# A change to a kernel

A Trainium2 kernel in raw Bass for eight cores. Each change is traced through the code before it is run; then its result is given, and at the end why.

## The inputs

From the reference program:

~~~python
kernel_name = 'mk_recurrent_d1_jaxref_1024_9f5075'
def setup_inputs(seed: int = 0):
    np.random.seed(seed)
    _w = jnp.asarray
    def _L0_attn_setup():
        import jax, jax.numpy as jnp
        import numpy as np
        DECAY_MIN = 0.9
        DECAY_MAX = 0.999
        def _reference_tuple_inner(x, Wq, Wk, Wv, Wo, bo, Wg, bg, decay_param):
            B, L, D = x.shape
            M = Wq.shape[1]
            decay = DECAY_MIN + jax.nn.sigmoid(decay_param) * (DECAY_MAX - DECAY_MIN)
            q = x @ Wq
            k = x @ Wk
            v = x @ Wv
            gates = jax.nn.sigmoid(x @ Wg + bg)[..., 0]
            S0 = jnp.zeros((B, M, M), x.dtype)
            def scan_fn(S, inp):
                q_t, k_t, v_t, g_t = inp
                gk = k_t * g_t[:, None]
                gv = v_t * g_t[:, None]
                S = decay * S + gk[:, :, None] * gv[:, None, :]
                out_t = jnp.einsum('bd,bde->be', q_t, S)
                return (S, out_t)
            S_final, outs = jax.lax.scan(scan_fn, S0, (q.transpose(1, 0, 2), k.transpose(1, 0, 2), v.transpose(1, 0, 2), gates.T))
            outs = outs.transpose(1, 0, 2)
            y = outs @ Wo + bo
            return (y, S_final)
        key = jax.random.key(seed)
        ks = jax.random.split(key, 6)
        B, L, D, M = (8, 4096, 1024, 64)
        s = 0.02
        return {'x': jax.random.normal(ks[0], (B, L, D), jnp.float32), 'Wq': jax.random.normal(ks[1], (D, M), jnp.float32) * s, 'Wk': jax.random.normal(ks[2], (D, M), jnp.float32) * s, 'Wv': jax.random.normal(ks[3], (D, M), jnp.float32) * s, 'Wo': jax.random.normal(ks[4], (M, D), jnp.float32) * s, 'bo': jnp.zeros((D,), jnp.float32), 'Wg': jax.random.normal(ks[5], (D, 1), jnp.float32) * s, 'bg': jnp.zeros((1,), jnp.float32), 'decay_param': jnp.full((1,), 0.5, jnp.float32)}
    _L0_attn_in = _L0_attn_setup()
    def _L0_ffn_setup():
        import jax, jax.numpy as jnp
        import numpy as np
        DIM = 1024
        HIDDEN = 3072
        SCALE = 1.0 / 127.0
        def _dequant(w_int, dtype):
            return w_int.astype(dtype) * jnp.asarray(SCALE, dtype)
        key = jax.random.key(seed)
        k_x, k_g, k_u, k_d = jax.random.split(key, 4)
        x = jax.random.normal(k_x, (4, 2048, DIM), dtype=jnp.float32)
        w_gate = jax.random.randint(k_g, (HIDDEN, DIM), -127, 128, dtype=jnp.int32)
        w_up = jax.random.randint(k_u, (HIDDEN, DIM), -127, 128, dtype=jnp.int32)
        w_down = jax.random.randint(k_d, (DIM, HIDDEN), -127, 128, dtype=jnp.int32)
        return {'x': x, 'w_gate': w_gate, 'w_up': w_up, 'w_down': w_down}
    _L0_ffn_in = _L0_ffn_setup()
    _d = {
        "L0_attn_x": _L0_attn_in["x"],
        "L0_attn_Wq": _L0_attn_in["Wq"],
        "L0_attn_Wk": _L0_attn_in["Wk"],
        "L0_attn_Wv": _L0_attn_in["Wv"],
        "L0_attn_Wo": _L0_attn_in["Wo"],
        "L0_attn_bo": _L0_attn_in["bo"],
        "L0_attn_Wg": _L0_attn_in["Wg"],
        "L0_attn_bg": _L0_attn_in["bg"],
        "L0_attn_decay_param": _L0_attn_in["decay_param"],
        "L0_ffn_w_gate": _L0_ffn_in["w_gate"],
        "L0_ffn_w_up": _L0_ffn_in["w_up"],
        "L0_ffn_w_down": _L0_ffn_in["w_down"],
    }
    _x0 = _d["L0_attn_x"]
    _d["L0_attn_x"] = jax.random.normal(jax.random.fold_in(jax.random.key(seed), 1), (4, 4096, 1024), dtype=_x0.dtype)
    del _x0
    return _d
~~~

## The kernel

This version passes the check below. Parts that the changes do not touch are left out, as marked.

~~~python
import numpy as np
import ml_dtypes
from contextlib import ExitStack
import concourse.bass as bass
import concourse.mybir as mybir
from concourse.bass_utils import run_bass_kernel_spmd
F32 = mybir.dt.float32
F16 = mybir.dt.float16
BF16 = mybir.dt.bfloat16
I32 = mybir.dt.int32
AF = mybir.ActivationFunctionType
OP = mybir.AluOpType
D = 1024
M = 64
H = 3072
N = 2048
NH = N // 2
NCH = N // 128
HCH = NCH // 2
NDC = D // 128
# ... lines 21 to 36 stand in the diff
              ("stats", 2), ("norm", 1), ("tr", 0), ("wa_load", 0),
# ... lines 38 to 109 stand in the diff
            order.append(("final_1", 7 + i))
        order += [("down_1", 8 + i), ("final_0", 8 + i)]
    order.append(("final_1", 15))
    return order
def build_nc():
    nc = bass.Bass("TRN2", target_bir_lowering=False)
    xpfm = nc.dram_tensor("xpfm", [8, 128, NDC * 256], F32, kind="ExternalInput").ap()
    xtm = nc.dram_tensor("xtm", [N, D], F32, kind="ExternalInput").ap()
# ... lines 118 to 122 left out
    out = nc.dram_tensor("out", [N, D], F32, kind="ExternalOutput").ap()
    order = stage_order()
    with ExitStack() as stack:
        E_ = stack.enter_context
        sb = lambda name, shape, dt: E_(nc.sbuf_tensor(name, shape, dt))
        xnT = sb("xnT", [128, NDC * NH], F16)
        wd = sb("wd", [128, NHC * 1024], BF16)
        hT = sb("hT", [128, NHC * NH], BF16)
# ... lines 131 to 138 stand in the diff
        kvs = sb("kvs", [128, HCH * 128], BF16)
# ... lines 140 to 150 stand in the diff
        cwn = sb("cwn", [128, 129], F32)
        bst = [sb(f"bst{i}", [128, 12], F32) for i in range(2)]
        mv = sb("mv", [128, 2 * NCH], F32)
        ve = sb("ve", [128, NCH], F32)
        rs = sb("rs", [128, NCH], F32)
        nb = sb("nb", [128, NCH], F32)
        su = sb("su", [128, 2 * NCH], F32)
        zo = sb("zo", [128, NCH], F32)
        zp = sb("zp", [128, NCH], F32)
        t16 = [sb(f"t16_{i}", [128, NCH], F32) for i in range(6)]
        g8 = sb("g8", [128, NCH], F32)
        gw8 = sb("gw8", [128, NCH], F32)
        gd8 = sb("gd8", [128, NCH], F32)
        e8 = [sb(f"e8_{i}", [128, HCH], F32) for i in range(3)]
        econst = sb("econst", [128, 1], F32)
        mhalf = sb("mhalf", [128, 1], F32)
# ... lines 167 to 177 stand in the diff
        ld_wo = sem("ld_wo")
        ld_x = [sem(f"ld_x{i}") for i in range(NXS)]
        ld_xp = [sem(f"ld_xp{i}") for i in range(2)]
        ld_gate = [sem(f"ld_gate{i}") for i in range(NGU)]
        ld_up = [sem(f"ld_up{i}") for i in range(NGU)]
# ... lines 183 to 188 left out
        pe_qkT = sem("pe_qkT")
        pe_px = sem("pe_px")
        pe_S0 = sem("pe_S0")
        pe_score = sem("pe_score")
# ... lines 193 to 198 stand in the diff
        act_xnT = sem("act_xnT")
# ... lines 200 to 205 stand in the diff
        dve_cw = sem("dve_cw")
        dve_bst = sem("dve_bst")
        dve_mv = sem("dve_mv")
        dve_ve = sem("dve_ve")
# ... lines 210 to 217 left out
        dve_pstep = sem("dve_pstep")
        dve_pve = sem("dve_pve")
        dve_pzn = sem("dve_pzn")
        dve_kvp = sem("dve_kvp")
# ... lines 222 to 227 stand in the diff
        pool_dec = sem("pool_dec")
        pool_pw = sem("pool_pw")
        pool_rs = sem("pool_rs")
# ... lines 231 to 235 left out
        def xnT_done(i):
            if xnT_by_act(i):
                return act_xnT, sum(xnT_by_act(j) for j in range(i + 1))
            return dve_xnT, sum(not xnT_by_act(j) for j in range(i + 1))
        def read_out(stage, i):
            if stage == "tr":
                return xnT_done(i)
            sem_of = {"cw": dve_cw, "kvg": dve_kvg, "qkT": act_qkT, "px": dve_px, "S0": dve_S0,
                      "score": dve_mask, "recur": dve_state}
            return sem_of[stage], i + 1
        side_bank, side_free, at = {}, {}, [None, None]
        for n, unit in enumerate(u for u in order if u[0] in SIDE and not (u[0] == "tr" and u[1] < 4)):
# ... lines 248 to 250 left out
            at[n % 2] = unit
        for i in range(4):
            side_bank["tr", i] = bank[2 + i]
        def gu_loads(idx):
            return 16 * (idx // NGU + 1)
        def hcols(hc, n0, n):
            return slice(hc * NH + n0, hc * NH + n0 + n)
# ... lines 258 to 323 stand in the diff
            pe.wait_ge(ld_const, 16)
            for stage, i in order:
                ps = side_bank.get((stage, i))
                if (stage, i) in side_free:
                    pe.wait_ge(*side_free[stage, i])
                if stage == "tr":
                    pe.wait_ge(act_norm, i + 1)
                    for dc in range(NDC):
                        mm = pe.transpose(out=ps.bitcast(F16)[:, dc * 128:(dc + 1) * 128],
                                          in_=xnt[i % 2][:, dc * 128:(dc + 1) * 128],
                                          identity=id16)
                    mm.then_inc(pe_tr, 1)
                elif stage == "cw":
                    pe.wait_ge(ld_wa, 16)
                    for dc in range(NDC):
                        mm = pe.matmul(out=ps[:, 0:129], lhsT=mean_w,
                                       rhs=wa[:, dc * WC:dc * WC + 129],
                                       start=(dc == 0), stop=(dc == NDC - 1))
                    mm.then_inc(pe_cw, 1)
                elif stage == "kvg":
                    pe.wait_ge(*xnT_done(i))
                    for dc in range(NDC):
                        c0 = dc * NH + (i % 8) * 128
                        mm = pe.matmul(out=ps[:, 0:WC], lhsT=xnT[:, c0:c0 + 128],
                                       rhs=wa[:, dc * WC:(dc + 1) * WC],
                                       start=(dc == 0), stop=(dc == NDC - 1))
                    mm.then_inc(pe_kvg, 1)
                elif stage == "qkT":
                    c = i % 8
                    pe.wait_ge(dve_kvg, i + 1)
                    pe.transpose(out=ps.bitcast(BF16)[0:M, 0:128], in_=qtk[:, c * 64:(c + 1) * 64],
                                 identity=idb)
                    pe.transpose(out=ps.bitcast(BF16)[0:M, 128:256],
# ... lines 357 to 375 stand in the diff
                elif stage == "S0":
                    pe.wait_ge(dve_kvp, 1)
                    for cc in range(NCH):
                        mm = pe.matmul(out=ps[0:M, 0:M], lhsT=kvp[:, cc * 128:cc * 128 + 64],
                                       rhs=kvp[:, cc * 128 + 64:(cc + 1) * 128],
                                       start=(cc == 0), stop=(cc == NCH - 1))
                    mm.then_inc(pe_S0, 1)
# ... lines 383 to 388 left out
                elif stage == "recur":
# ... lines 390 to 397 left out
                    v_c = kvs[:, c * 128 + 64:(c + 1) * 128]
                    pe.matmul(out=ps[0:M, 0:128], lhsT=v_c, rhs=pt[i % 2][:], start=True, stop=False)
                    pe.matmul(out=ps[0:M, 0:128], lhsT=S_bf[i % 2][:],
# ... lines 401 to 414 stand in the diff
            for stage, i in order:
                ps = side_bank.get((stage, i))
                if stage == "stats":
                    v.wait_ge(ld_x[i % NXS], 16 * (i // NXS + 1))
                    v.bn_stats(out=bst[i % 2][:, 0:6], in_=xs[i % NXS][:, 0:512])
                    v.bn_stats(out=bst[i % 2][:, 6:12],
                               in_=xs[i % NXS][:, 512:1024]).then_inc(dve_bst, 1)
# ... lines 422 to 424 left out
                    v.tensor_scalar(out=ve[:, i:i + 1], in0=mv[:, 2 * i + 1:2 * i + 2], scalar1=EPS,
                                    scalar2=None, op0=OP.add).then_inc(dve_ve, 1)
                elif stage == "norm":
                    v.wait_ge(pool_rs, i + 1)
                    v.scalar_tensor_tensor(out=nb[:, i:i + 1], in0=mv[:, 2 * i:2 * i + 1], scalar=-1.0,
                                           in1=rs[:, i:i + 1], op0=OP.mult,
                                           op1=OP.mult).then_inc(dve_nb, 1)
                elif stage == "tr" and not xnT_by_act(i):
                    v.wait_ge(pe_tr, i + 1)
                    v.tensor_copy(out=bass.AP(xnT, (i % 8) * 128, [[NDC * NH, 128], [NH, NDC], [1, 128]]),
                                  in_=ps.bitcast(F16)[:]).then_inc(dve_xnT, 1)
                elif stage == "decay_1":
                    v.wait_ge(pool_dec, 1)
                    v.tensor_scalar(out=dtmp[1][:], in0=dtmp[0][:], scalar1=1.0, scalar2=None,
                                    op0=OP.add).then_inc(dve_dcy, 1)
# ... lines 440 to 442 left out
                    v.tensor_scalar(out=dcy[:], in0=dtmp[2][:], scalar1=DECAY_MAX - DECAY_MIN,
                                    scalar2=DECAY_MIN, op0=OP.mult,
                                    op1=OP.add).then_inc(dve_dcy, 1)
# ... lines 446 to 509 left out
                elif stage == "px_gates_1":
                    v.wait_ge(pool_prs, 1)
                    v.tensor_tensor(out=t16[3][:], in0=zp[:], in1=t16[2][:],
                                    op=OP.mult).then_inc(dve_pstep, 1)
                    v.wait_ge(dve_pstep, 4)
                    v.tensor_scalar(out=t16[0][:], in0=t16[3][:], scalar1=bgb, scalar2=None,
                                    op0=OP.add).then_inc(dve_pzn, 1)
                elif stage == "px_gates_2":
                    v.wait_ge(pool_pe, 1)
                    v.wait_ge(pool_pw, 2)
                    v.tensor_scalar(out=t16[5][:], in0=t16[4][:], scalar1=1.0, scalar2=None,
                                    op0=OP.add).then_inc(dve_pstep, 1)
# ... lines 522 to 524 left out
                    v.tensor_tensor(out=t16[0][:], in0=t16[3][:], in1=t16[2][:],
                                    op=OP.mult).then_inc(dve_pstep, 1)
                    v.wait_ge(dve_pstep, 7)
                    v.tensor_tensor(out=t16[1][:], in0=t16[0][:], in1=t16[0][:],
                                    op=OP.mult).then_inc(dve_pstep, 1)
                    v.wait_ge(dve_pstep, 8)
                    v.tensor_tensor(out=t16[5][:], in0=t16[1][:], in1=pw[:, 4:4 + NCH],
                                    op=OP.mult).then_inc(dve_pstep, 1)
                    v.wait_ge(dve_pstep, 9)
                    v_all = bass.AP(kvp, 64, [[NCH * 128, 128], [128, NCH], [1, 64]])
                    v.tensor_tensor(out=v_all, in0=v_all,
                                    in1=bass.AP(t16[5], 0, [[NCH, 128], [1, NCH], [0, 64]]),
                                    op=OP.mult).then_inc(dve_kvp, 1)
                elif stage == "S0":
                    v.wait_ge(pe_S0, 1)
                    v.tensor_copy(out=S_bf[0][:], in_=ps[0:M, 0:M]).then_inc(dve_S0, 1)
                elif stage == "mask":
                    v.wait_ge(pe_score, i + 1)
                    v.scalar_tensor_tensor(out=pt[i % 2][:], in0=side_bank["score", i][:, 0:128],
                                           scalar=gd8[:, i:i + 1], in1=tril,
# ... lines 545 to 562 stand in the diff
                    v.wait_ge(act_final, 2 * i + dh + 1)
                    if dh == 0:
                        v.wait_ge(pe_wo, i + 1)
                        v.wait_ge(ld_res[i % 2], 16 * (i // 2 + 1))
                    v.tensor_tensor(out=gf[:, cols], in0=gf[:, cols], in1=bank[4 + dh][:],
                                    op=OP.mult).then_inc(dve_sg, 1)
                    v.wait_ge(dve_sg, 2 * i + dh + 1)
                    v.tensor_tensor(out=xr[i % 2][:, cols], in0=gf[:, cols],
                                    in1=xr[i % 2][:, cols], op=OP.add).then_inc(dve_res, 1)
        @block.scalar
        def _(s):
# ... lines 574 to 576 left out
            for stage, i in order:
                ps = side_bank.get((stage, i))
                if stage == "norm":
# ... lines 580 to 582 left out
                    s.activation(out=xnt[i % 2][:], in_=xs[i % NXS][:], func=AF.Identity,
                                 scale=rs[:, i:i + 1], bias=nb[:, i:i + 1]).then_inc(act_norm, 1)
                elif stage == "tr" and xnT_by_act(i):
                    s.wait_ge(pe_tr, i + 1)
                    s.activation(out=bass.AP(xnT, (i % 8) * 128, [[NDC * NH, 128], [NH, NDC], [1, 128]]),
                                 in_=ps.bitcast(F16)[:], func=AF.Copy).then_inc(act_xnT, 1)
                elif stage == "qkT":
                    c = i % 8
                    s.wait_ge(pe_qkT, i + 1)
# ... lines 592 to 607 stand in the diff
                    if i >= 1:
                        s.wait_ge(dve_res, 2 * i + dh - 1)
                    s.activation(out=gf[:, dh * 512:(dh + 1) * 512],
                                 in_=bank[2 * (i % 2) + dh][:], func=AF.Silu,
                                 scale=QS).then_inc(act_final, 1)
        @block.gpsimd
        def _(g):
            def load_gu(idx):
                buf, hc = gu[idx % NGU], idx % NHC
                g.dma_start(out=buf[:, 0:1024],
                            in_=wgu[hc][:, 0:1024]).then_inc(ld_gate[idx % NGU], 16)
                g.dma_start(out=buf[:, 1024:2048],
                            in_=wgu[hc][:, 1024:2048]).then_inc(ld_up[idx % NGU], 16)
            for stage, i in order:
# ... lines 622 to 625 left out
                elif stage == "decay_0":
                    g.wait_ge(ld_const, 16)
                    g.wait_ge(dve_const, 1)
                    g.tensor_tensor(out=dtmp[0][:], in0=econst[:], in1=decb,
                                    op=OP.pow).then_inc(pool_dec, 1)
                elif stage == "decay_1":
                    g.wait_ge(dve_dcy, 3)
                    g.tensor_tensor(out=pw[:, 0:4], in0=bass.AP(dcy, 0, [[1, 128], [0, 4]]),
                                    in1=pexp[:, 0:4], op=OP.pow).then_inc(pool_pw, 1)
                elif stage == "decay_2":
                    g.tensor_tensor(out=pw[:, 4:4 + NCH], in0=bass.AP(dcy, 0, [[1, 128], [0, NCH]]),
                                    in1=pexp[:, 4:4 + NCH], op=OP.pow).then_inc(pool_pw, 1)
                elif stage == "stats":
                    g.wait_ge(dve_ve, i + 1)
                    g.tensor_tensor(out=rs[:, i:i + 1], in0=ve[:, i:i + 1], in1=mhalf[:],
                                    op=OP.pow).then_inc(pool_rs, 1)
                elif stage == "gates_0":
                    g.wait_ge(dve_zn, i + 1)
                    g.tensor_tensor(out=e8[1][:], in0=bass.AP(econst, 0, [[1, 128], [0, HCH]]),
                                    in1=e8[0][:], op=OP.pow).then_inc(pool_e, 1)
                elif stage == "px_gates_0":
                    g.wait_ge(dve_pve, 1)
                    g.tensor_tensor(out=t16[2][:], in0=t16[1][:],
                                    in1=bass.AP(mhalf, 0, [[1, 128], [0, NCH]]),
                                    op=OP.pow).then_inc(pool_prs, 1)
                elif stage == "px_gates_1":
                    g.wait_ge(dve_pzn, 1)
                    g.tensor_tensor(out=t16[4][:], in0=bass.AP(econst, 0, [[1, 128], [0, NCH]]),
                                    in1=t16[0][:], op=OP.pow).then_inc(pool_pe, 1)
# ... lines 655 to 680 stand in the diff
                                in_=xtm[i * 128:(i + 1) * 128, :]).then_inc(ld_res[i % 2], 16)
                elif stage == "final_1":
                    y.wait_ge(dve_res, 2 * i + 2)
                    y.dma_start(out=out[i * 128:(i + 1) * 128, :],
                                in_=xr[i % 2][:]).then_inc(st_out[i % 2], 16)
# ... lines 686 to 695 left out
def make_in_maps(L0_attn_x, L0_attn_Wq, L0_attn_Wk, L0_attn_Wv, L0_attn_Wo,
# ... lines 697 to 734 left out
    for c in range(NCH):
        cexp[:, 4 + c] = N - 1 - 128 * c - p
    cst[:, 260 + NCH] = dp[0]
    cst[:, 261 + NCH] = bg[0]
    in_maps = []
    for core in range(8):
        b, hf = core // 2, core % 2
# ... lines 742 to 748 stand in the diff
        in_maps.append({
            "xpfm": xp, "xtm": xs, "wall": wall_t, "wob": wob_c,
            "wgu": wgu_c, "wdt": wdt_c, "cst": cst,
# ... lines 752 to 763 left out
    for core in range(8):
# ... lines 765 to 767 left out
~~~

## The check

Each version is built for the chip and then run in the instruction-level simulator with its race detector on. The run must end, and the outputs must be finite and agree with the reference within bounds. A version can fail by a data race, a semaphore race, a deadlock, NaN or inf, wrong values, a read of memory that it has not written, or a refusal by the build. The simulator fills memory that was never written with NaN and refuses most reads of bytes that still belong to an earlier tile. The race detector takes semaphore waits and drains, with what follows from them, as order. Queue order serves between TensorE's matmuls and transposes, except in the row-tile case below; on another engine it does not order a compute instruction's write after an earlier compute instruction's read, whatever the distance. It also counts as data races, when nothing orders them, two engines on one PSUM bank and 32-partition quadrant, reads included; two matmuls from different row tiles of one tiling mode into one bank and quadrant; and two Pool instructions in which different Q7 cores both read or both write the same 16 partitions, the cores being counted from each operand's start partition. A wait on an engine's compute instruction covers its earlier compute instructions. Most reads of SBUF or PSUM bytes last written under another tensor's name are refused, padding included.

## Change 1, to the kernel above

~~~diff
--- before.py
+++ after.py
@@ -21,16 +21,14 @@
 NHC = H // 128
 WC = 194
 NXS = 4
-NGU = 4
+NGU = 5
+NPAIR = NHC // 2
 NCST = 64 + 192 + 4 + NCH + 2
 QS = float(np.float32(1.0 / 127.0))
 EPS = 1e-5
 DECAY_MIN, DECAY_MAX = 0.9, 0.999
 SIDE = ("tr", "cw", "kvg", "qkT", "px", "S0", "score", "recur")
-HALF_0 = ([(0, 0), (1, 0), (0, 1), (1, 1)]
-          + [(hc, nh) for hc in range(2, NHC) for nh in range(2)])
-HALF_1 = [(hc, nh) for hc in range(NHC) for nh in range(2)]
-FFN = HALF_0 + HALF_1
+PLAIN = [(0, 0), (1, 0), (0, 1), (1, 1)]
 def stage_order():
     order = [("x_load", i) for i in range(NXS)]
     order += [("decay_0", 0), ("stats", 0), ("stats", 1), ("norm", 0), ("gu_load", 0),
@@ -38,72 +36,64 @@
               ("stats", 3), ("norm", 2), ("gu_load", 1), ("tr", 1), ("norm", 3),
               ("tr", 2), ("tr", 3), ("decay_1", 0)]
     order += [("x_load", i) for i in range(4, 8)]
-    head = {0: [("stats", 4), ("norm", 4), ("stats", 5), ("h", 0), ("norm", 5)],
-            1: [("tr", 4), ("kvg", 0), ("stats", 6), ("norm", 6), ("h", 1), ("gu_load", 2),
-                ("tr", 5), ("kvg", 1), ("stats", 7), ("norm", 7), ("tr", 6), ("kvg", 2),
-                ("tr", 7), ("kvg", 3), ("gu_load", 3)]}
-    slots = [[] for _ in range(2 * NHC)]
-    slots[2] = [("kvg", 4), ("px_load", 0)]
-    slots[3] = [("cw", 0), ("kvg", 5), ("decay_2", 0)]
-    slots[4] = [("kvg", 6), ("px_load", 1)]
+    order += [("plain", 0), ("stats", 4), ("norm", 4), ("stats", 5), ("h", 0), ("norm", 5),
+              ("stats", 6), ("gu_load", 2), ("stats", 7)]
+    order += [("plain", 1), ("tr", 4), ("kvg", 0), ("norm", 6), ("h", 1), ("gu_load", 3),
+              ("tr", 5), ("kvg", 1), ("norm", 7), ("tr", 6), ("kvg", 2),
+              ("gu_load", 4), ("tr", 7), ("kvg", 3)]
+    order += [("plain", 2), ("TS_0", 1), ("h", 2), ("kvg", 4), ("px_load", 0)]
+    order += [("plain", 3), ("TS_1", 1), ("h", 3), ("kvg", 5), ("decay_2", 0)]
+    slots = [[] for _ in range(4 * NPAIR)]
+    slots[4] = [("kvg", 6), ("px_load", 1), ("cw", 0)]
     slots[5] = [("kvg", 7)]
     slots[7] = [("gates_0", 0)]
     slots[9] = [("gates_1", 0)]
-    for t in range(8):
-        at = 6 + 4 * t
-        slots[at - 2].append(("px_sq", t))
-        slots[at].append(("px", 2 * t))
-        slots[at + 2].append(("px", 2 * t + 1))
-        if t + 2 < 8:
-            slots[at + 2].append(("px_load", t + 2))
-        slots[11 + 2 * t].append(("qkT", t))
-    for i in range(NXS):
-        slots[26 + 4 * i].append(("x_load", 8 + i))
-    slots[35] += [("stats", 8)]
-    slots[37] += [("px_gates_0", 0), ("norm", 8)]
-    slots[39] += [("px_gates_1", 0), ("stats", 9)]
-    slots[41] += [("px_gates_2", 0), ("norm", 9)]
+    for i in range(16):
+        slots[5 + 2 * i].append(("px_sq", i))
+        slots[7 + 2 * i].append(("px", i))
+        if i % 2 == 1 and i // 2 + 2 < 8:
+            slots[7 + 2 * i].append(("px_load", i // 2 + 2))
+    for c in range(HCH):
+        slots[10 + 2 * c].append(("qkT", c))
+    slots[38] += [("px_gates_0", 0)]
+    slots[40] += [("px_gates_1", 0)]
+    slots[41] += [("px_gates_2", 0)]
     slots[42] += [("S0", 0)]
-    slots[44] += [("stats", 10)]
     for k in range(5):
         slots[43 + k] += [("score", k), ("mask", k)]
         if k > 0:
             slots[43 + k].append(("recur", k - 1))
-    for pos in range(2 * NHC):
-        order.append(("gate_up", pos))
+    for pos in range(4, 4 * NPAIR):
+        order.append(("win", pos))
         order += [("wd_load", n) for n in range(NHC) if 6 + n * 3 // 2 == pos]
-        if pos in head:
-            order += head[pos]
-        else:
-            order += [("h", pos)] + slots[pos]
+        order += slots[pos]
+    order += [("x_load", 8 + i) for i in range(NXS)]
+    between = [[("recur", 4)], [("recur", 5), ("tr", 8)], [("recur", 6), ("tr", 10)],
+               [("recur", 7), ("tr", 12)], [("tr", 14), ("kvg", 9)], [("kvg", 11), ("kvg", 12), ("TS_0", 12)],
+               [("kvg", 14), ("TS_1", 12)], [("qkT", 8)]]
+    behind = [[("score", 5), ("mask", 5), ("stats", 8), ("norm", 8), ("stats", 9), ("norm", 9)],
+              [("score", 6), ("mask", 6), ("tr", 9), ("x_load", 12), ("stats", 10), ("norm", 10),
+               ("x_load", 13), ("stats", 11), ("norm", 11)],
+              [("score", 7), ("mask", 7), ("tr", 11), ("x_load", 14), ("stats", 12), ("norm", 12),
+               ("x_load", 15), ("stats", 13), ("norm", 13)],
+              [("tr", 13), ("kvg", 8), ("stats", 14), ("norm", 14), ("stats", 15), ("norm", 15)],
+              [("tr", 15), ("kvg", 10)], [("kvg", 13)], [("kvg", 15)], [("qkT", 9)]]
     for i in range(HCH):
         order += [("res_load", i), ("down_0", i)]
         if i > 0:
-            order += [("final_1", i - 1), ("kvg", 7 + i)]
-        if 4 + i < HCH:
-            order.append(("recur", 4 + i))
-        order += [("down_1", i), ("final_0", i), ("tr", 8 + i)]
-        if 5 + i < HCH:
-            order += [("score", 5 + i), ("mask", 5 + i)]
-        if i + NXS < HCH:
-            order.append(("x_load", 8 + i + NXS))
-        if i + 3 < HCH:
-            order.append(("stats", 8 + i + 3))
-        if i + 2 < HCH:
-            order.append(("norm", 8 + i + 2))
+            order.append(("final_1", i - 1))
+        order += between[i] + [("down_1", i), ("final_0", i)] + behind[i]
     order.append(("final_1", HCH - 1))
-    slots = [[] for _ in range(2 * NHC)]
-    slots[1] = [("kvg", 15)]
-    for c in range(HCH):
-        slots[3 + c].append(("qkT", 8 + c))
-    slots[3].append(("gates_0", 1))
-    slots[5].append(("gates_1", 1))
+    slots = [[] for _ in range(4 * NPAIR)]
+    for c in range(2, HCH):
+        slots[c].append(("qkT", 8 + c))
+    slots[2].append(("gates_0", 1))
+    slots[4].append(("gates_1", 1))
     for k in range(HCH):
-        slots[14 + 2 * k] += [("score", 8 + k), ("mask", 8 + k)]
-        slots[15 + 2 * k] += [("recur", 8 + k)]
-    for pos in range(2 * NHC):
-        order += [("gate_up", 2 * NHC + pos), ("h", 2 * NHC + pos)]
-        order += slots[pos]
+        slots[12 + 3 * k] += [("score", 8 + k), ("mask", 8 + k)]
+        slots[14 + 3 * k] += [("recur", 8 + k)]
+    for pos in range(4 * NPAIR):
+        order += [("win", 4 * NPAIR + pos)] + slots[pos]
     for i in range(HCH):
         order += [("res_load", 8 + i), ("down_0", 8 + i)]
         if i > 0:
@@ -131,8 +121,9 @@
         gu = [sb(f"gu{i}", [128, 2048], F16) for i in range(NGU)]
         xs = [sb(f"xs{i}", [128, D], F32) for i in range(NXS)]
         xnt = [sb(f"xnt{i}", [128, D], F16) for i in range(2)]
-        xp = [sb(f"xp{i}", [128, NDC * 256], BF16) for i in range(2)]
-        xpsq = [sb(f"xpsq{i}", [128, NDC * 256], BF16) for i in range(2)]
+        xpsq = [sb(f"xpsq{i}", [128, NDC * 128], BF16) for i in range(2)]
+        S_w = [sb(f"S_w{i}", [128, 1024], F16) for i in range(4)]
+        m5 = [sb(f"m5_{i}", [128, 512], F32) for i in range(2)]
         wa = sb("wa", [128, NDC * WC], BF16)
         wo = sb("wo", [M + 1, D], BF16)
         kv = sb("kv", [128, HCH * 128], BF16)
@@ -140,11 +131,10 @@
         kvp = sb("kvp", [128, NCH * 128], BF16)
         qtk = sb("qtk", [128, HCH * 64], BF16)
         qkT = sb("qkT", [M, HCH * 256], BF16)
-        outsa = sb("outsa", [M + 1, N], BF16)
+        outsa = sb("outsa", [M + 1, NH], BF16)
         pt = [sb(f"pt{i}", [128, 128], BF16) for i in range(2)]
         S_bf = [sb(f"S_bf{i}", [M, M], BF16) for i in range(2)]
-        sg = [sb(f"sg{i}", [128, 512], F32) for i in range(2)]
-        gf = sb("gf", [128, D], F32)
+        sg_all = sb("sg_all", [128, 3 * 512], F32)
         xr = [sb(f"xr{i}", [128, D], F32) for i in range(2)]
         con = sb("con", [128, NCST], F32)
         pw = sb("pw", [128, 4 + NCH], F32)
@@ -167,11 +157,16 @@
         dtmp = [sb(f"dtmp{i}", [128, 1], F32) for i in range(3)]
         dcy = sb("dcy", [128, 1], F32)
         tscr = sb("tscr", [128, 1], F32)
+        T_w = [t[:].bitcast(F16) for t in xs]
+        xp = [t[:].bitcast(BF16) for t in xr]
+        sg = [sg_all[:, 512 * i:512 * i + 512] for i in range(3)]
+        gf = sg_all[:, 0:1024]
         id16 = con[:, 0:64].bitcast(F16)
         idb, tril, mean_w = (con[:, 64 * i:64 * i + 64].bitcast(BF16) for i in range(1, 4))
         pexp = con[:, 256:260 + NCH]
         decb, bgb = con[:, 260 + NCH:261 + NCH], con[:, 261 + NCH:262 + NCH]
         bank = [E_(nc.psum_tensor(f"bank{i}", [128, 512], F32)) for i in range(8)]
+        W_A, W_B, W_D = bank[4:6], bank[0:2], bank[2:4]
         sem = lambda name: E_(nc.semaphore(name))
         ld_const = sem("ld_const")
         ld_wa = sem("ld_wa")
@@ -193,6 +188,13 @@
         pe_recur = sem("pe_recur")
         pe_gate = sem("pe_gate")
         pe_up = sem("pe_up")
+        pe_m1 = sem("pe_m1")
+        pe_m2 = sem("pe_m2")
+        pe_m3 = sem("pe_m3")
+        pe_m4 = sem("pe_m4")
+        pe_m5 = sem("pe_m5")
+        pe_m6 = sem("pe_m6")
+        pe_m7 = sem("pe_m7")
         pe_down = sem("pe_down")
         pe_wo = sem("pe_wo")
         act_norm = sem("act_norm")
@@ -200,6 +202,7 @@
         act_qkT = sem("act_qkT")
         act_pxsq = sem("act_pxsq")
         act_silu = sem("act_silu")
+        act_seed = sem("act_seed")
         act_final = sem("act_final")
         dve_const = sem("dve_const")
         dve_dcy = sem("dve_dcy")
@@ -222,6 +225,9 @@
         dve_S0 = sem("dve_S0")
         dve_mask = sem("dve_mask")
         dve_state = sem("dve_state")
+        dve_T = sem("dve_T")
+        dve_S = sem("dve_S")
+        dve_add = sem("dve_add")
         dve_h = sem("dve_h")
         dve_sg = sem("dve_sg")
         dve_res = sem("dve_res")
@@ -258,66 +264,108 @@
         block = stack.enter_context(nc.Block())
         @block.tensor
         def _(pe):
-            def gate_up(pos):
-                half, k = pos // (2 * NHC), pos % (2 * NHC)
-                hc, nh = FFN[pos]
-                idx = half * NHC + hc
-                buf = gu[idx % NGU]
-                gate, up = bank[2 * (pos % 3)], bank[2 * (pos % 3) + 1]
+            def plain(k):
+                hc, nh = PLAIN[k]
+                buf = gu[hc % NGU]
+                gate, up = bank[2 * (k % 3)], bank[2 * (k % 3) + 1]
                 if nh == 0:
-                    pe.wait_ge(ld_gate[idx % NGU], gu_loads(idx))
+                    pe.wait_ge(ld_gate[hc % NGU], gu_loads(hc))
                 if hc == 0:
-                    pe.wait_ge(*xnT_done(half * 8 + nh * 4))
-                    pe.wait_ge(*xnT_done(half * 8 + nh * 4 + 3))
-                if half == 1 and k < 3:
-                    pe.wait_ge(act_final, 16 if k else 14)
-                    if k == 2:
-                        pe.wait_ge(dve_sg, 16)
-                elif pos >= 3:
-                    pe.wait_ge(act_silu, pos - 2)
-                    pe.wait_ge(dve_h, pos - 2)
+                    pe.wait_ge(*xnT_done(nh * 4))
+                    pe.wait_ge(*xnT_done(nh * 4 + 3))
+                if k >= 3:
+                    pe.wait_ge(act_silu, k - 2)
+                    pe.wait_ge(dve_h, k - 2)
                 for dc in range(NDC):
                     mm = pe.matmul(out=gate[:], lhsT=buf[:, dc * 128:(dc + 1) * 128],
                                    rhs=xnT[:, dc * NH + nh * 512:dc * NH + nh * 512 + 512],
                                    start=(dc == 0), stop=(dc == NDC - 1))
                 mm.then_inc(pe_gate, 1)
                 if nh == 0:
-                    pe.wait_ge(ld_up[idx % NGU], gu_loads(idx))
+                    pe.wait_ge(ld_up[hc % NGU], gu_loads(hc))
                 for dc in range(NDC):
                     mm = pe.matmul(out=up[:], lhsT=buf[:, 1024 + dc * 128:1024 + (dc + 1) * 128],
                                    rhs=xnT[:, dc * NH + nh * 512:dc * NH + nh * 512 + 512],
                                    start=(dc == 0), stop=(dc == NDC - 1))
                 mm.then_inc(pe_up, 1)
+            def product(out, weight, moving, start):
+                for d in range(4):
+                    mm = pe.matmul(out=out[:], lhsT=weight(d), rhs=moving(d), start=(start and d == 0),
+                                   stop=(d == 3), skip_group_check=True)
+                return mm
+            def win(k):
+                g, q = k // 4, k % 4
+                w, half, first = g - 1, g // NPAIR, g in (1, NPAIR)
+                buf = [gu[(2 * g + i) % NGU] for i in range(2)]
+                A = lambda m, r, c: lambda d: buf[r - 1][:, m * 1024 + (4 * c - 4 + d) * 128:
+                                                         m * 1024 + (4 * c - 3 + d) * 128]
+                B = lambda r, c: lambda d: xnT[:, (4 * r - 4 + d) * NH + (c - 1) * 512:
+                                               (4 * r - 4 + d) * NH + c * 512]
+                S = lambda i, m: lambda d: S_w[i - 1][:, m * 512 + d * 128:m * 512 + (d + 1) * 128]
+                T = lambda i: lambda d: T_w[i - 1][:, d * 512:(d + 1) * 512]
+                if q == 0:
+                    if g == NPAIR:
+                        pe.wait_ge(dve_sg, 15)
+                    else:
+                        pe.wait_ge(act_silu, 4 * g)
+                    product(W_A[0], A(0, 1, 1), B(1, 1), True).then_inc(pe_m1, 1)
+                    if first:
+                        pe.wait_ge(dve_S, 4 * w + 1)
+                    product(W_D[0], S(1, 0), T(1), True).then_inc(pe_m5, 1)
+                    if g == NPAIR:
+                        pe.wait_ge(dve_sg, 16)
+                    else:
+                        pe.wait_ge(dve_h, 4 * g)
+                    product(W_A[1], A(1, 1, 1), B(1, 1), True).then_inc(pe_m1, 1)
+                    product(W_D[1], S(1, 1), T(1), True).then_inc(pe_m5, 1)
+                elif q == 1:
+                    if first:
+                        pe.wait_ge(dve_S, 4 * w + 2)
+                    pe.wait_ge(act_seed, 4 * w + 1)
+                    product(W_A[0], S(2, 0), T(2), False).then_inc(pe_m6, 1)
+                    product(W_B[0], A(0, 1, 2), B(2, 1), False).then_inc(pe_m2, 1)
+                    pe.wait_ge(act_seed, 4 * w + 3)
+                    product(W_A[1], S(2, 1), T(2), False).then_inc(pe_m6, 1)
+                    product(W_B[1], A(1, 1, 2), B(2, 1), False).then_inc(pe_m2, 1)
+                elif q == 2:
+                    if first:
+                        pe.wait_ge(dve_S, 4 * w + 4)
+                    pe.wait_ge(dve_add, 4 * w + 1)
+                    product(W_A[0], S(3, 0), T(3), False).then_inc(pe_m7, 1)
+                    product(W_D[0], S(4, 0), B(2, 2), False).then_inc(pe_m3, 1)
+                    pe.wait_ge(dve_add, 4 * w + 2)
+                    product(W_A[1], S(3, 1), T(3), False).then_inc(pe_m7, 1)
+                else:
+                    if first:
+                        pe.wait_ge(dve_T, 4 * half + 4)
+                    pe.wait_ge(dve_add, 4 * w + 3)
+                    product(W_A[0], A(0, 2, 2), T(4), False).then_inc(pe_m4, 1)
+                    product(W_D[1], S(4, 1), B(2, 2), False).then_inc(pe_m3, 1)
+                    pe.wait_ge(dve_add, 4 * w + 4)
+                    product(W_A[1], A(1, 2, 2), T(4), False).then_inc(pe_m4, 1)
             def down(i, dh):
                 for hc in range(NHC):
+                    if i % 8 == 0 and dh == 0 and hc == NHC - 2:
+                        pe.wait_ge(dve_h, (i // 8 + 1) * 4 * NPAIR)
                     mm = pe.matmul(out=bank[2 * (i % 2) + dh][:],
                                    lhsT=hT[:, hcols(hc, (i % 8) * 128, 128)],
                                    rhs=wd[:, hc * 1024 + dh * 512:hc * 1024 + dh * 512 + 512],
                                    start=(hc == 0), stop=(hc == NHC - 1))
                 mm.then_inc(pe_down, 1)
             def down_0(i):
-                half, c = i // 8, i % 8
-                last = half * 2 * NHC + 2 * NHC - 1
-                if c == 0:
-                    pe.wait_ge(dve_h, last)
-                    pe.wait_ge(act_silu, last)
+                if i == 0:
                     pe.wait_ge(ld_wd, 16 * NHC)
-                if c == 2:
-                    pe.wait_ge(dve_h, last + 1)
-                if c >= 2:
+                if i % 8 >= 2:
                     pe.wait_ge(act_final, 2 * (i - 2) + 2)
                 down(i, 0)
             def down_1(i):
-                half, c = i // 8, i % 8
-                if c == 0:
-                    pe.wait_ge(dve_h, (half + 1) * 2 * NHC)
                 if i == 0:
                     pe.wait_ge(ld_wo, 16)
-                if c >= 1:
+                if i % 8 >= 1:
                     pe.wait_ge(dve_sg, 2 * i)
                 pe.wait_ge(dve_state, i + 1)
                 for dh in range(2):
-                    mm = pe.matmul(out=bank[4 + dh][:], lhsT=outsa[:, i * 128:(i + 1) * 128],
+                    mm = pe.matmul(out=bank[4 + dh][:], lhsT=outsa[:, (i % 8) * 128:(i % 8 + 1) * 128],
                                    rhs=wo[:, dh * 512:(dh + 1) * 512], start=True, stop=True)
                 mm.then_inc(pe_wo, 1)
                 down(i, 1)
@@ -357,19 +405,16 @@
                                  in_=kv[:, c * 128:c * 128 + 64],
                                  identity=idb).then_inc(pe_qkT, 1)
                 elif stage == "px":
-                    t, j = i // 2, i % 2
-                    if j == 0:
+                    t, c0 = i // 2, i % 2 * 1024
+                    if i % 2 == 0:
                         pe.wait_ge(ld_xp[t % 2], 16 * (t // 2 + 1))
                     for dc in range(NDC):
-                        c0 = dc * 256 + j * 128
-                        pe.matmul(out=ps[:, 0:130], lhsT=xp[t % 2][:, c0:c0 + 128],
+                        pe.matmul(out=ps[:, 0:130], lhsT=xp[t % 2][:, c0 + dc * 128:c0 + (dc + 1) * 128],
                                   rhs=wa[:, dc * WC:dc * WC + 130],
                                   start=(dc == 0), stop=(dc == NDC - 1))
-                    if j == 0:
-                        pe.wait_ge(act_pxsq, t + 1)
+                    pe.wait_ge(act_pxsq, i + 1)
                     for dc in range(NDC):
-                        c0 = dc * 256 + j * 128
-                        mm = pe.matmul(out=ps[:, 130:131], lhsT=xpsq[t % 2][:, c0:c0 + 128],
+                        mm = pe.matmul(out=ps[:, 130:131], lhsT=xpsq[i % 2][:, dc * 128:(dc + 1) * 128],
                                        rhs=wa[:, 129:130],
                                        start=(dc == 0), stop=(dc == NDC - 1))
                     mm.then_inc(pe_px, 1)
@@ -401,14 +446,45 @@
                               rhs=qkT[:, c * 256:c * 256 + 128], start=False, stop=True)
                     pe.matmul(out=ps[0:M, 128:192], lhsT=kvs[:, c * 128:c * 128 + 64], rhs=v_c,
                               start=True, stop=True).then_inc(pe_recur, 1)
-                elif stage == "gate_up":
-                    gate_up(i)
+                elif stage == "plain":
+                    plain(i)
+                elif stage == "win":
+                    win(i)
                 elif stage == "down_0":
                     down_0(i)
                 elif stage == "down_1":
                     down_1(i)
         @block.vector
         def _(v):
+            def B_blk(r, c):
+                return bass.AP(xnT, (4 * r - 4) * NH + (c - 1) * 512, [[NDC * NH, 128], [NH, 4], [1, 512]])
+            def A_blk(g, r, c):
+                return bass.AP(gu[(2 * g + r - 1) % NGU], (4 * c - 4) * 128,
+                               [[2048, 128], [1024, 2], [1, 512]])
+            def wait_weights(g, r):
+                idx = 2 * g + r - 1
+                v.wait_ge(ld_gate[idx % NGU], gu_loads(idx))
+                v.wait_ge(ld_up[idx % NGU], gu_loads(idx))
+            def S1(g):
+                wait_weights(g, 2)
+                v.tensor_tensor(out=S_w[0][:], in0=A_blk(g, 2, 1), in1=A_blk(g, 2, 2),
+                                op=OP.add).then_inc(dve_S, 1)
+            def S2(g):
+                wait_weights(g, 1)
+                v.wait_ge(dve_S, 4 * (g - 1) + 1)
+                v.tensor_tensor(out=S_w[1][:], in0=S_w[0][:], in1=A_blk(g, 1, 1),
+                                op=OP.subtract).then_inc(dve_S, 1)
+            def S3(g):
+                v.tensor_tensor(out=S_w[2][:], in0=A_blk(g, 1, 1), in1=A_blk(g, 2, 1),
+                                op=OP.subtract).then_inc(dve_S, 1)
+            def S4(g):
+                v.wait_ge(dve_S, 4 * (g - 1) + 2)
+                v.tensor_tensor(out=S_w[3][:], in0=A_blk(g, 1, 2), in1=S_w[1][:],
+                                op=OP.subtract).then_inc(dve_S, 1)
+            def h_of(g, r, c, up, silu):
+                v.scalar_tensor_tensor(out=hT[:, hcols((2 * g + r - 1) % NHC, (c - 1) * 512, 512)],
+                                       in0=up, scalar=QS, in1=silu, op0=OP.mult,
+                                       op1=OP.mult).then_inc(dve_h, 1)
             v.memset(econst[:], float(np.exp(-1.0)))
             v.memset(outsa[M:M + 1, :], 1.0)
             v.memset(mhalf[:], -0.5).then_inc(dve_const, 1)
@@ -545,18 +621,80 @@
                                            op0=OP.mult, op1=OP.mult).then_inc(dve_mask, 1)
                 elif stage == "recur":
                     v.wait_ge(pe_recur, i + 1)
-                    v.tensor_copy(out=outsa[0:M, i * 128:(i + 1) * 128], in_=ps[0:M, 0:128])
+                    c = i % 8
+                    if i >= 8:
+                        v.wait_ge(pe_wo, i - 7)
+                    v.tensor_copy(out=outsa[0:M, c * 128:(c + 1) * 128], in_=ps[0:M, 0:128])
                     v.scalar_tensor_tensor(out=S_bf[1 - i % 2][:], in0=S_bf[i % 2][:],
                                            scalar=pw[0:M, 3:4], in1=ps[0:M, 128:192],
                                            op0=OP.mult, op1=OP.add).then_inc(dve_state, 1)
                 elif stage == "h":
-                    hc, nh = FFN[i]
+                    hc, nh = PLAIN[i]
                     v.wait_ge(act_silu, i + 1)
                     v.wait_ge(pe_up, i + 1)
                     v.scalar_tensor_tensor(out=hT[:, hcols(hc, nh * 512, 512)],
                                            in0=bank[2 * (i % 3) + 1][:], scalar=QS,
-                                           in1=sg[i % 2][:], op0=OP.mult,
+                                           in1=sg[i % 2], op0=OP.mult,
                                            op1=OP.mult).then_inc(dve_h, 1)
+                elif stage == "TS_0":
+                    w, half = i - 1, i // NPAIR
+                    if half == 1:
+                        v.wait_ge(pe_m4, 2 * w)
+                    v.wait_ge(*xnT_done(8 * half + 4))
+                    v.wait_ge(*xnT_done(8 * half + 7))
+                    v.tensor_tensor(out=T_w[0], in0=B_blk(1, 2), in1=B_blk(1, 1),
+                                    op=OP.subtract).then_inc(dve_T, 1)
+                    S1(i)
+                    v.wait_ge(dve_T, 4 * half + 1)
+                    v.tensor_tensor(out=T_w[1], in0=B_blk(2, 2), in1=T_w[0],
+                                    op=OP.subtract).then_inc(dve_T, 1)
+                    S2(i)
+                elif stage == "TS_1":
+                    half = i // NPAIR
+                    v.tensor_tensor(out=T_w[2], in0=B_blk(2, 2), in1=B_blk(1, 2),
+                                    op=OP.subtract).then_inc(dve_T, 1)
+                    S3(i)
+                    S4(i)
+                    v.wait_ge(dve_T, 4 * half + 2)
+                    v.tensor_tensor(out=T_w[3], in0=B_blk(2, 1), in1=T_w[1],
+                                    op=OP.subtract).then_inc(dve_T, 1)
+                elif stage == "win":
+                    g, q = i // 4, i % 4
+                    w = g - 1
+                    following = g % NPAIR != NPAIR - 1
+                    if q == 1:
+                        if following:
+                            v.wait_ge(pe_m5, 2 * w + 2)
+                            S1(g + 1)
+                        for m in range(2):
+                            v.wait_ge(act_seed, 4 * w + 2 * m + 2)
+                            v.wait_ge(pe_m6, 2 * w + m + 1)
+                            v.tensor_tensor(out=W_D[m][:], in0=W_A[m][:], in1=m5[m][:],
+                                            op=OP.add).then_inc(dve_add, 1)
+                        if following:
+                            S2(g + 1)
+                        v.wait_ge(act_silu, 4 * g + 1)
+                        v.wait_ge(pe_m2, 2 * w + 2)
+                        h_of(g, 1, 1, W_B[1][:], sg[0])
+                    elif q == 2:
+                        for m in range(2):
+                            v.wait_ge(pe_m7, 2 * w + m + 1)
+                            v.tensor_tensor(out=m5[m][:], in0=W_A[m][:], in1=m5[m][:],
+                                            op=OP.add).then_inc(dve_add, 1)
+                        if following:
+                            S3(g + 1)
+                    elif q == 3:
+                        v.wait_ge(act_silu, 4 * g + 2)
+                        v.wait_ge(dve_add, 4 * w + 4)
+                        h_of(g, 2, 2, m5[1][:], sg[1])
+                        v.wait_ge(act_silu, 4 * g + 3)
+                        v.wait_ge(pe_m3, 2 * w + 2)
+                        h_of(g, 1, 2, W_D[1][:], sg[2])
+                        v.wait_ge(act_silu, 4 * g + 4)
+                        v.wait_ge(pe_m4, 2 * w + 2)
+                        h_of(g, 2, 1, W_A[1][:], sg[0])
+                        if following:
+                            S4(g + 1)
                 elif stage in ("final_0", "final_1"):
                     dh = int(stage == "final_1")
                     cols = slice(dh * 512, (dh + 1) * 512)
@@ -592,16 +730,45 @@
                     s.activation(out=qkT[:, c * 256:(c + 1) * 256], in_=ps.bitcast(BF16)[0:M, 0:256],
                                  func=AF.Copy).then_inc(act_qkT, 1)
                 elif stage == "px_sq":
-                    s.wait_ge(ld_xp[i % 2], 16 * (i // 2 + 1))
+                    t = i // 2
+                    if i % 2 == 0:
+                        s.wait_ge(ld_xp[t % 2], 16 * (t // 2 + 1))
                     if i >= 2:
-                        s.wait_ge(pe_px, 2 * i - 2)
-                    s.activation(out=xpsq[i % 2][:], in_=xp[i % 2][:], func=AF.Square).then_inc(act_pxsq, 1)
-                elif stage == "gate_up":
+                        s.wait_ge(pe_px, i - 1)
+                    s.activation(out=xpsq[i % 2][:], in_=xp[t % 2][:, i % 2 * 1024:i % 2 * 1024 + 1024],
+                                 func=AF.Square).then_inc(act_pxsq, 1)
+                elif stage == "plain":
                     s.wait_ge(pe_gate, i + 1)
                     if i >= 2:
                         s.wait_ge(dve_h, i - 1)
-                    s.activation(out=sg[i % 2][:], in_=bank[2 * (i % 3)][:], func=AF.Silu,
+                    s.activation(out=sg[i % 2], in_=bank[2 * (i % 3)][:], func=AF.Silu,
                                  scale=QS).then_inc(act_silu, 1)
+                elif stage == "win":
+                    g, q = i // 4, i % 4
+                    w = g - 1
+                    if q == 0:
+                        for m in range(2):
+                            s.wait_ge(pe_m1, 2 * w + m + 1)
+                            s.activation(out=W_B[m][:], in_=W_A[m][:],
+                                         func=AF.Copy).then_inc(act_seed, 1)
+                            s.wait_ge(pe_m5, 2 * w + m + 1)
+                            s.activation(out=m5[m][:], in_=W_D[m][:],
+                                         func=AF.Copy).then_inc(act_seed, 1)
+                    elif q == 1:
+                        s.wait_ge(pe_m2, 2 * w + 1)
+                        s.activation(out=sg[0], in_=W_B[0][:], func=AF.Silu,
+                                     scale=QS).then_inc(act_silu, 1)
+                    elif q == 2:
+                        s.wait_ge(dve_add, 4 * w + 3)
+                        s.activation(out=sg[1], in_=m5[0][:], func=AF.Silu,
+                                     scale=QS).then_inc(act_silu, 1)
+                        s.wait_ge(pe_m3, 2 * w + 1)
+                        s.activation(out=sg[2], in_=W_D[0][:], func=AF.Silu,
+                                     scale=QS).then_inc(act_silu, 1)
+                    else:
+                        s.wait_ge(pe_m4, 2 * w + 1)
+                        s.activation(out=sg[0], in_=W_A[0][:], func=AF.Silu,
+                                     scale=QS).then_inc(act_silu, 1)
                 elif stage in ("final_0", "final_1"):
                     dh = int(stage == "final_1")
                     s.wait_ge(pe_down, 2 * i + dh + 1)
@@ -655,26 +822,37 @@
                 elif stage == "px_load":
                     if i >= 2:
                         g.wait_ge(pe_px, 2 * (i - 2) + 2)
-                        g.wait_ge(act_pxsq, i - 1)
-                    g.dma_start(out=xp[i % 2][:], in_=xpfm[i]).then_inc(ld_xp[i % 2], 16)
+                        g.wait_ge(act_pxsq, 2 * (i - 2) + 2)
+                    g.dma_start(out=xp[i % 2], in_=xpfm[i]).then_inc(ld_xp[i % 2], 16)
                 elif stage == "wd_load":
                     if i == 0:
                         g.dma_start(out=wo[:], in_=wob).then_inc(ld_wo, 16)
                     g.dma_start(out=wd[:, i * 1024:(i + 1) * 1024], in_=wdt[i]).then_inc(ld_wd, 16)
-                elif stage == "gate_up" and FFN[i][1] == 1:
-                    idx = i // (2 * NHC) * NHC + FFN[i][0]
-                    if idx + NGU < 2 * NHC:
-                        g.wait_ge(pe_up, i + 1)
-                        load_gu(idx + NGU)
+                elif stage == "plain" and i >= 2:
+                    g.wait_ge(pe_up, i + 1)
+                    load_gu(i + 3)
+                elif stage == "win":
+                    pair, w = i // 4, i // 4 - 1
+                    if i % 4 == 1 and 2 * pair + 5 < 2 * NHC:
+                        g.wait_ge(pe_m2, 2 * w + 2)
+                        load_gu(2 * pair + 5)
+                    elif i % 4 == 3 and 2 * pair + 6 < 2 * NHC:
+                        g.wait_ge(pe_m4, 2 * w + 2)
+                        load_gu(2 * pair + 6)
         @block.sync
         def _(y):
             for stage, i in order:
                 if stage == "x_load":
-                    if i >= NXS:
+                    if 8 <= i < 12:
+                        y.wait_ge((pe_m5, pe_m6, pe_m7, pe_m4)[i - 8], 2 * (NPAIR - 1))
+                    elif i >= NXS:
                         y.wait_ge(act_norm, min(i - NXS + 2, 4) if i < 8 else i - NXS + 1)
                     y.dma_start(out=xs[i % NXS][:],
                                 in_=xtm[i * 128:(i + 1) * 128, :]).then_inc(ld_x[i % NXS], 16)
                 elif stage == "res_load":
+                    if i == 0:
+                        y.wait_ge(pe_px, NCH)
+                        y.wait_ge(act_pxsq, NCH)
                     if i >= 2:
                         y.wait_ge(st_out[i % 2], 16 * (i // 2))
                     y.dma_start(out=xr[i % 2][:],
@@ -742,7 +920,7 @@
         xs = np.ascontiguousarray(x[b, hf * N:(hf + 1) * N, :])
         if hf == 1:
             xp = np.ascontiguousarray(
-                x[b, 0:N, :].T.reshape(NDC, 128, 8, 256).transpose(2, 1, 0, 3)
+                x[b, 0:N, :].T.reshape(NDC, 128, 8, 2, 128).transpose(2, 1, 3, 0, 4)
                 .reshape(8, 128, NDC * 256))
         else:
             xp = np.zeros((8, 128, NDC * 256), f32)
~~~

### Trace

1. Hunks in order.
- Constants: NGU 4 to 5, NPAIR = 12, PLAIN replaces FFN.
- `stage_order`: `plain` 0..3, `TS_0`/`TS_1`, `win` 4..47 and 48..95, new slots, `between`/`behind`.
- SBUF: `xp` tensors, `sg` pair and `gf` go; `xpsq` halves; `S_w` x4, `m5` x2, fifth `gu`, `sg_all` come; `outsa` halves; `T_w` views `xs`, `xp` views `xr`. W_A = banks 4,5, W_B = banks 0,1, W_D = banks 2,3.
- Semaphores pe_m1..pe_m7, act_seed, dve_T, dve_S, dve_add.
- PE: `plain`, `product`, `win`, new `down` waits, `px` by half tile.
- DVE: S and T operands, `win`, `recur` into half-size `outsa`.
- ACT: seeds, silus, `px_sq` by half tile. Pool: new `gu` loads. SP: new waits for `x_load` 8..11 and `res_load` 0. Host: `xp` layout.

2. Space, per partition. Added: 4096 (gu4) + 8192 (S_w) + 4096 (m5) = 16384. Removed: 8192 (xp) + 4096 (xpsq) + 2048 (outsa) + 2048 (sg and gf 8192 to 6144) = 16384. The net is 0 bytes, so the fit is unchanged.

3. Arithmetic. S1 = A21+A22, S2 = S1-A11, S3 = A11-A21, S4 = A12-S2; T1 = B12-B11, T2 = B22-T1, T3 = B22-B12, T4 = B21-T2. W_B = P1+P2 = C11. W_A = P1+P6, then +P7, then +A22·T4 = C21. W_D = P1+P6+P5, then +S4·B22 = C12. m5 = U3+P5 = C22. This is the Winograd form with T4's sign flipped, consistently. S stays within ±508, exact in F16. T rounds once per step, less coarsely than the bf16 `hT`.

4. Does the accumulation onto seeds hold? W_B is seeded by ACT and continued with `start=False`. The Trainium skill's PSUM page says that such a matmul adds only where the written bit is set, and that ACT and DVE writes leave the bits alone. Banks 0,1 were fully written by plain 3 (3 % 3 = 0), and in half 1 by `down`. W_D's bits are set by P5 in the same window. The bits are set in every trip.

5. First window, g=1, w=0. PE waits act_silu 4, which frees banks 4 and 2 of gates 2 and 1; dve_S 1 covers T1, issued before S1. Then dve_h 4 frees bank 5 and bank 3. ACT's copy into bank 1 waits pe_m1 2, issued after PE's dve_h 4, so h 3's read is over. These bank handovers close.

6. Is S_w safe against reuse? S1(g+1) waits `pe_m5, 2 * w + 2`; DVE's read in S2(g) is covered by S4(g)'s wait on dve_S 4(g-1)+2. S2(g+1) comes behind pe_m6 2w+2, and its wait for S1(g+1) also covers S4(g)'s read of S_w[1]. S3 sits behind pe_m7 2w+2, S4 behind pe_m3 2w+2. As to data ready for PE: S1(g) lies before the adds of window g-1, S2 and S3 before dve_h 4g, S4(g) before dve_add 4w+1. All four are ordered.

7. The `gu` ring. Loads 0..4 come from `gu_load`; plain 2 loads 5 over gu[0] after pe_up 3, plain 3 loads 6 over gu[1] after pe_up 4. In window g, q=1 loads 2g+5 into gu[2g % 5], the r=1 buffer of the same pair:
`g.wait_ge(pe_m2, 2 * w + 2)` then `load_gu(2 * pair + 5)`.
PE's own reads of that buffer (P1, P2) are finished by then. DVE also reads it: S2 and S3 read A11, S4 reads A12 (columns 512..1023 and 1536..2047). Is S4(g) finished by pe_m2 2w+2?

8. Where S4(g) stands for g > 1, g = 12 apart: at the end of q=3 of window g-1, behind `h_of(g, 2, 1, W_A[1][:], sg[0])`, the fourth h, which brings dve_h to 4g. PE in window g waits act_silu 4g, dve_h 4g, act_seed 4w+1 and 4w+3 before the second m2 product. dve_h 4g is signalled by the instruction before S4(g), so it does not cover S4(g). The seeds on ACT wait only pe_m1 and pe_m5. The first PE wait behind S4(g) is `pe.wait_ge(dve_add, 4 * w + 1)` in q=2, after m2.

9. By number.
- g=1: `TS_1` stands before `("h", 3)`, so dve_h 4 covers S4(1). Load 7 is ordered.
- g=2: S4(2) ends `win` 7. Pool's `gates_0` in slot 7 waits dve_zn 1, a DVE instruction after it; load 9 is ordered by that side stage.
- g=3: S4(3) ends `win` 11 and reads gu[6 % 5] = gu[1]. Pool at `win` 13 waits pe_m2 6 and loads 11 into gu[11 % 5] = gu[1]. Between them PE passes px 2 and qkT 1; Pool has the q=3 load behind pe_m4 and `wd_load`s. px 3, the next unit that would need px 2's read-out, follows `win` 13. Part of the side-bank mapping is left out, so a second case is taken without it.
- g=14: S4(14) ends `win` 55 and reads gu[28 % 5] = gu[3]. The slots of positions 56 and 57 are empty. PE's waits are act_silu 56, dve_h 56 and act_seed 53 and 55. Pool waits pe_m2 28 and loads 33 into gu[3]. qkT 15 in slot 55 waits dve_kvg 16, signalled long before. Nothing orders the DVE read before the DMA write.
This is a write after read with no path, on both halves of the load.

10. The other load, q=3: 2g+6 over the r=2 buffer after pe_m4 2w+2. Its DVE readers S1(g) and S3(g) precede dve_h 4g, which PE waited on; at g=12 they precede dve_sg 15, which PE waited on. That one closes.

11. Aliases. T_w over `xs` in half 0: xnT_done(7) follows PE's transposes and so the norms 4..7. `x_load` 8..11 wait m5, m6, m7, m4 at 22, the last readers of T1..T4; DVE's own T reads lie before them. `res_load` 0 waits pe_px 16 and act_pxsq 16 over `xp`. `TS_0` 12 waits pe_m4 22 and xnT_done(12) and (15). The F16 and F32 views share one tensor name, so no foreign-name read arises.

12. Half turn. `down` 0 waits dve_h 48 before chunks 22 and 23, the only `hT` columns of the last pair. At g=12, dve_sg 15 and 16 cover banks 4 and 5, act_final before them covers banks 2 and 3, and the `gf` add of dh 0 lies before dve_sg 16, so ACT may write sg[0]; sg[1] waits for an add behind the last dve_res. `outsa` reuse waits `pe_wo, i - 7`. No cycle appears: S1(g+1) needs load 2g+3, issued in window g-1. The mixed 2-D and 3-D operand shapes hold equal counts; whether the builder accepts them for `tensor_tensor` is not settled by the printed lines.

13. Weighing. The space, the algebra, the written bits and the aliases hold. The `gu` reload at q=1 waits only for PE's readers, while S4(g) on DVE reads the same buffer and is signalled by nothing that the waiting chain sees. The missing path does not depend on timing, so the race detector should report it, first around g=3. The forecast is a data race on `gu`; a shape refusal by the build is the smaller alternative.

Verdict before the run: it fails with a data race (chance of passing: 12 in 100).

### Result

The version failed with a data race.

~~~text
RaceCondition: Single-core race (core 0)
READ(gu2) without proper synchronization with prior op WRITE(gu2) that updates ld_gate2 to 16, but this READ only waited on ld_gate2 >= 0. The prior op is SDMA packets on SWDGE queue 0 (qPoolDynamic) engines 0,1,2,3,4,5,6,7,8,9,10,11,12,13,14,15 (#5 on engine 0).
Prior Instruction I-5336 :  PL DMACopy out=[dt.float16@gu2_set:[[2048, 128], [1, 1024]]] in=[dt.int32@wgu_set+524288:[[2048, 128], [1, 1024]]] queue=qPoolDynamic mode=Copy oob_is_err=True cce_op=AluOpType.bypass single_packet=False ant_dge_precooked=False  update:S[ld_gate2]+=16
Current Instruction I-256 :  PE Matmult out=[dt.float32@bank4_set:[[512, 128], [1, 512]]] in=[dt.float16@xnT_set:[[8192, 128], [1, 512]], dt.float16@gu2_set:[[2048, 128], [1, 128]]] start_tensor_calc=True stop_tensor_calc=False tile_size=(128, 128) tile_position=(0, 0) 
~~~

## Trying a fix

The message's read is the first matmul of `win` 4: `A(0, 1, 1)` takes gu[2 * 1 % 5] = gu2 into W_A[0] = bank4. The write is the gate half of load 2, raising ld_gate2 to 16; PE has waited for nothing there. The change's `win` leaves weight arrival to DVE, but S2(1), which waits ld_gate2, follows h 1, while act_silu 4 implies only dve_h 2. The dve_h 4 wait comes two products too late. At g=12, dve_sg 15 already covers S2(12). PE needs ld_gate before P1; that leaves the P1 start independent of DVE. The reverse handover also lacks a wait: steps 8 and 9 found S4(g) still reading the buffer that Pool reloads. Pool needs dve_S 4 * w + 4.

~~~diff
--- before.py
+++ after.py
@@ -309,4 +309,6 @@
                     else:
                         pe.wait_ge(act_silu, 4 * g)
+                    if first:
+                        pe.wait_ge(ld_gate[2 * g % NGU], gu_loads(2 * g))
                     product(W_A[0], A(0, 1, 1), B(1, 1), True).then_inc(pe_m1, 1)
                     if first:
@@ -836,4 +838,5 @@
                     if i % 4 == 1 and 2 * pair + 5 < 2 * NHC:
                         g.wait_ge(pe_m2, 2 * w + 2)
+                        g.wait_ge(dve_S, 4 * w + 4)
                         load_gu(2 * pair + 5)
                     elif i % 4 == 3 and 2 * pair + 6 < 2 * NHC:
~~~

For g=1 PE waits ld_gate2 16; for g=12 it waits ld_gate4 80, reached by load 24. Each window adds four to dve_S, so 4 * w + 4 names S4(g), including g=12 through `TS_1`. S4(g) stands before the load in stage order and needs no later Pool work, so no cycle appears. No space is added. A further fault in left-out side-bank lines or in the values remains the main risk. Chance of passing: 80 in 100.

The patched version passed the check.

The pass confirms that no reported race remains and that both waits close into a run that ends with right values; it was not run on a chip. The patch cures the reported fault. At g=12 the `ld_gate` wait adds nothing needed, because dve_sg 15 already covers S2(12). The `dve_S` hunk was not tested alone; it orders the reload behind S4(g), which reads the same buffer. "independent of DVE" is false: act_silu 4 still implies dve_h 2.

## Why change 1 failed

The rule that decides: by the DMA page in the Trainium skill the data has landed only when the semaphore has its full 16, and each reader needs a path from a wait or a drain that shows this. The removed `gate_up` gave PE one by waiting `ld_gate[idx % NGU]` for every chunk; `plain` keeps it for chunks 0 and 1 alone. Later windows inherit it, as act_silu 4g depends on an add that follows S2(g), or, at g = 12, as dve_sg 15 does.

For the reload, the last read on every engine must be ordered before the DMA write. Before the change PE alone read `gu`, so Pool's `pe_up` wait was enough.

Engines are unsynchronised, so a chip whose load is late would multiply old bytes (not run).

The trace in hindsight. The trace reached a race by another cause than the one reported. Step 5 checked only banks and T1 for window 1 and never asked who orders load 2 before P1. Step 13's forecast "first around g=3" is false: the report is at g = 1, on a load that PE has not waited for. The fault of steps 8 and 9 recounts as real: for g = 14, load 33 and chunk 28 both use gu[3], Pool waits pe_m2 28, and no printed wait covers S4(14). The patched version closes it with dve_S 4w+4 = 56, though no run reported it. Step 9 at g = 2 and g = 3 leaned on left-out lines. Step 12's doubt about 2-D and 3-D operand shapes is settled: the patched version keeps them and builds.

To carry over. When a change moves a buffer's load wait to another engine, check for every trip, and the first one by itself, that every reader, the matmul included, has a wait path from that load. Before each reload, check that the last read on every engine is covered, the new reader's included.
